# Relational graph convolution layer with highway gate over normalised node features

A Trainium2 kernel in Tile, and a series of changes to it. Each change is traced through the code, then its result is given.

The kernel normalises the node features and keeps them transposed as Strassen operands in `h_op`. For every step `s` (relation, root and gate weights) and block pair `i` it calls `product`, which forms seven half-size products. Within pairs of blocks, `First`, `Second`, `Third` and `Fifth` split some of these products once more. TensorE accumulates in PSUM tiles of the tags `ps`, `ps_n`, `ps_b` and `ps_q`, while VectorE and ScalarE form operand sums and evacuate results, and indirect DMAs move edge rows through DRAM. Tile generates the semaphores from tracked tile accesses and hands out slots per tag.

## The inputs

The reference program's inputs, by name, type and shape:

~~~text
x: float32 [1250, 1024]
src: int32 [20000]
dst: int32 [20000]
edge_type_8: int32 [20000]
L0_gnn_weight: float32 [8, 1024, 1024]
L0_gnn_root: float32 [1024, 1024]
L0_gnn_bias: float32 [1024]
L0_gnn_w_gate: float32 [2048, 1024]
L0_gnn_b_gate: float32 [1024]
~~~

## The kernel

This version passes the check below. Parts that the changes do not touch are left out, as marked.

~~~python
from contextlib import ExitStack
from itertools import zip_longest
import concourse.bass as bass
import concourse.tile as tile
from concourse import mybir
from concourse.masks import make_identity
from concourse._compat import with_exitstack
F32 = mybir.dt.float32
BF16 = mybir.dt.bfloat16
I32 = mybir.dt.int32
I16 = mybir.dt.int16
U16 = mybir.dt.uint16
AF = mybir.ActivationFunctionType
OP = mybir.AluOpType
AX = mybir.AxisListType
EPS = 1e-5
@with_exitstack
def tile_rgcn_highway(
    ctx: ExitStack,
    tc: tile.TileContext,
    x: bass.AP,
    src: bass.AP,
# ... lines 23 to 30 left out
):
# ... lines 32 to 35 left out
    P = 128
    N, D = x.shape
    R = weight.shape[0]
    E = src.shape[0]
    KC = D // P
    KQ = KC // 2
    Q = D // 2
    H = Q // 2
    ND = -(-N // P)
    NP = ND // 2
    NCH = -(-E // P)
    EL = E - (NCH - 1) * P
    G = 2
    R0 = (0, 5, R)
    K = ((28, 14, 13, 12, 11, 10, 9, 8, 7, 6), (20, 10, 8, 7, 7, 6, 5, 5, 4, 3))
    EARLY = 3
    SLOTS = max(max(k) for k in K)
    MORE = 4
    KEYS = ND * P
    NHI = G * ND
    FAR = 1 << 20
    CG = 4
    AT = 4
    GOT = 5
    UB = 4
    LATE = 4
    TICK = 9
    FIFTHS = (1, 4)
    IDLE = 12
    A11, A12, A22, S1, S2, S3, S4 = range(7)
    A21 = S3
    no_wait = mybir.DependencyQuery.ANY_SYNC
    def nrows(d):
        return min(P, N - d * P)
    def block(d):
        return slice(d * P, d * P + nrows(d))
    def nedges(c):
        return P if c < NCH - 1 else EL
    const = ctx.enter_context(tc.tile_pool(name="const", bufs=1))
    keep = ctx.enter_context(tc.tile_pool(name="keep", bufs=1))
    wpool = ctx.enter_context(tc.tile_pool(name="wpool", bufs=1))
    rows = ctx.enter_context(tc.tile_pool(name="rows", bufs=4))
    dram = ctx.enter_context(tc.tile_pool(name="dram", bufs=1, space=bass.MemoryType.DRAM))
    psum = ctx.enter_context(tc.tile_pool(name="psum", bufs=1, space=bass.MemoryType.PSUM))
    h_dram = dram.tile([N, D], F32, name="h_dram")
    u_dram = [dram.tile([N, D], F32, name=f"u_dram{g}") for g in range(G - 1)]
    hr_dram = dram.tile([N, D], F32, name="hr_dram")
    z_dram = dram.tile([N, D], F32, name="z_dram")
    xh_dram = dram.tile([N, D], F32, name="xh_dram")
    last_dram = dram.tile([N, D], F32, name="last_dram")
    keys_dram = dram.tile([NCH * P], I16, name="keys_dram")
    los_dram = dram.tile([NCH * P], I16, name="los_dram")
    y = [dram.tile([(R0[g + 1] - R0[g]) * N, D], F32, name=f"y{g}") for g in range(G)]
    table = dram.tile([G * KEYS * SLOTS, 1], I32, name="table")
    table_more = dram.tile([G * KEYS * MORE, 1], I32, name="table_more")
    edges_dram = dram.tile([3, P, NCH], F32, name="edges_dram")
    val_dram = dram.tile([G, KEYS], F32, name="val_dram")
    node_dram = [dram.tile([KEYS, 1], I32, name=f"node_dram{g}") for g in range(G)]
    narrow, kept = [False], []
    def bank():
        return psum.tile([P, 512], F32, name="ps", bufs=4)
    def sum_bank(odd):
        if odd:
            if not kept:
                kept.append(bank())
                nc.tensor.matmul(kept[0].rearrange("p (c k) -> p c k", c=CG), ident,
                                 ident[:, None, :].to_broadcast([P, CG, P]), start=True, stop=True)
            return kept[0]
        return psum.tile([P, CG, P], F32, name="ps_n", bufs=1).rearrange("p c k -> p (c k)")
    def lead():
        return psum.tile([P, 512], F32, name="ps_b", bufs=2)
    wbuf = [wpool.tile([P, KQ, Q], F32, name=f"w{i}") for i in range(9)]
    class Factors:
        def __init__(self, w, old=None):
            self.w, self.old = w, old
        def load(self, i, j, to, queue=None, k=slice(0, KQ)):
            queue = queue or (nc.scalar if self.old else nc.sync)
            queue.dma_start(to[:, k], self.w[i * Q + k.start * P:i * Q + k.stop * P,
                                             j * Q:(j + 1) * Q]
                            .rearrange("(k p) n -> p k n", p=P))
            return to
        def load_first(self, k=slice(0, KQ)):
            old = self.old
            if old is None:
                free = wbuf
                self.place = dict(b11=free[0], t3=free[1], b22=free[2], t1=free[3], t2=free[4],
                                  b21=free[5], t4=free[6])
                self.spare = free[7:]
            else:
                p = old.place
                self.place = dict(b11=old.spare[0], t3=old.spare[1], b22=p["b11"], t1=p["t1"],
                                  t2=p["t2"], b21=p["t3"], t4=p["b22"])
                self.spare = [p["b21"], p["t4"]]
            p = self.place
            self.of = {A11: p["b11"], A12: p["b21"], S4: p["b22"], S1: p["t1"], S2: p["t2"],
                       S3: p["t3"], A22: p["t4"]}
            self.load(0, 0, p["b11"], k=k)
        def load_next(self):
            self.load(0, 1, self.place["t3"], nc.sync)
        def load_b22(self):
            self.load(1, 1, self.place["b22"])
        def load_b21(self):
            self.load(1, 0, self.place["b21"])
        def make_t1(self, k=slice(0, KQ)):
            p = self.place
            nc.vector.tensor_sub(p["t1"][:, k], p["t3"][:, k], p["b11"][:, k])
        def make_t2(self, k=slice(0, KQ)):
            p = self.place
            nc.vector.tensor_sub(p["t2"][:, k], p["b22"][:, k], p["t1"][:, k])
        def make_t3(self):
            p = self.place
            nc.vector.tensor_sub(p["t3"], p["b22"], p["t3"])
        def make_t4(self):
            p = self.place
            nc.vector.tensor_sub(p["t4"], p["b21"], p["t2"])
    class Second:
        def __init__(self, f, i):
            b = f.place["b21"]
            f0, f1 = [t.rearrange("p k n -> p (k n)") for t in f.spare]
            self.b11, self.b12, self.b21, self.b22 = [
                b[:, k:k + 2, c:c + H] for k in (0, 2) for c in (0, H)]
            self.t1, self.t2, self.t3, self.t4 = [
                f0[:, k * Q:(k + 1) * Q].rearrange("p (k n) -> p k n", k=2) for k in range(4)]
            self.s1, self.s2, self.s3, self.s4 = [
                f1[:, k * H:(k + 1) * H].rearrange("p (k n) -> p k n", k=2) for k in range(4)]
            self.p1_p6, self.p5, self.p7 = f1[:, 2 * Q:3 * Q], f1[:, 3 * Q:3 * Q + H], \
                f1[:, 3 * Q + H:]
            self.a11, self.a12, self.a21, self.a22 = [
                h_op[i + o][:, A12, k:k + 2] for o in (0, 1) for k in (0, 2)]
        def right(self, k):
            to, a, b = ((self.t1, self.b12, self.b11), (self.t2, self.b22, self.t1),
                        (self.t3, self.b22, self.b12), (self.t4, self.b21, self.t2))[k]
            nc.vector.tensor_sub(to, a, b)
        def left(self):
            nc.vector.tensor_add(self.s1, self.a21, self.a22)
            nc.vector.tensor_sub(self.s2, self.s1, self.a11)
        def next_left(self):
            nc.vector.tensor_sub(self.s3, self.a11, self.a21)
            nc.vector.tensor_sub(self.s4, self.a12, self.s2)
        def add(self, p, a, b, fresh=False):
            for k in range(2):
                nc.tensor.matmul(p, a[:, k, :], b[:, k, :], start=(fresh and k == 0),
                                 stop=(k == 1), skip_group_check=True)
        def first(self):
            self.b, self.c = [bank()[:, :H] for _ in range(2)]
            self.add(self.b, self.a11, self.b11, True)
            nc.scalar.copy(self.p1_p6[:, :H], self.b)
            self.add(self.c, self.s1, self.t1, True)
            nc.scalar.copy(self.p5, self.c)
        def sixth(self):
            self.add(self.b, self.s2, self.t2)
            nc.scalar.copy(self.p1_p6[:, H:], self.b)
            self.add(self.c, self.s4, self.b22)
        def seventh(self):
            self.add(self.b, self.s3, self.t3)
            nc.scalar.copy(self.p7, self.b)
        def fourth(self):
            self.add(self.b, self.a22, self.t4)
        def second(self):
            self.a = bank()[:, :H]
            self.add(self.a, self.a12, self.b21, True)
        def to_first(self, to):
            nc.vector.tensor_add(to[:, :Q], to[:, :Q], self.p1_p6)
            nc.vector.tensor_add(to[:, H:Q], to[:, H:Q], self.c)
        def second_to_first(self, to):
            nc.vector.tensor_add(to[:, :H], to[:, :H], self.a)
        def to_second(self, to):
            nc.vector.tensor_add(to[:, H:Q], to[:, H:Q], self.p5)
            nc.vector.tensor_add(to[:, H:Q], to[:, H:Q], self.p7)
        def fourth_to_second(self, to):
            nc.vector.tensor_add(to[:, :H], to[:, :H], self.b)
    class Third:
# ... lines 208 to 214 left out
        def sums(self):
            nc.vector.tensor_add(self.s1, self.a21, self.a22)
            nc.vector.tensor_sub(self.t1, self.b12, self.b11)
            nc.vector.tensor_sub(self.s2, self.s1, self.a11)
            nc.vector.tensor_sub(self.t2, self.b22, self.t1)
        def next_sums(self):
            nc.vector.tensor_sub(self.s1, self.a11, self.a21)
            nc.vector.tensor_sub(self.t1, self.b22, self.b12)
            nc.vector.tensor_sub(self.s2, self.a12, self.s2)
            nc.vector.tensor_sub(self.t2, self.b21, self.t2)
        def hold(self):
            self.c0 = sum_bank(0)
            return self.c0
        def second(self, c):
            Second.add(self, c[:, :H], self.a12, self.b21)
        def first(self, p):
            self.b = psum.tile([P, CG, P], F32, name="ps_q", bufs=1).rearrange(
# ... lines 232 to 239 left out
        def last(self, c):
            Second.add(self, self.b, self.s1, self.t1)
            Second.add(self, self.c0[:, H:], self.s2, self.b22)
            Second.add(self, c[:, :H], self.a22, self.t2)
        def first_to(self, to):
            nc.vector.tensor_add(to, to, self.p)
            nc.vector.tensor_add(to[:, H:], to[:, H:], self.c)
        def fifth_to(self, to):
            nc.vector.tensor_add(to[:, H:], to[:, H:], self.c)
# ... lines 249 to 263 left out
        def sums(self):
            Third.sums(self)
        def next_sums(self):
            Third.next_sums(self)
# ... lines 268 to 285 left out
        def fifth_to(self):
            nc.vector.tensor_add(self.to1[:, H:], self.to1[:, H:], self.p5)
    class Fifth:
# ... lines 289 to 296 left out
        def sums(self):
            Third.sums(self)
        def next_sums(self):
            Third.next_sums(self)
        def begin(self):
            self.to0 = sum_bank(0)
            self.x = bank()[:, :H]
            Second.add(self, self.x, self.a11, self.b11, True)
            nc.scalar.copy(self.to0[:, :H], self.x)
        def second(self):
            Second.add(self, self.to0[:, :H], self.a12, self.b21)
# ... lines 308 to 320 left out
        def fifth_to(self):
            nc.vector.tensor_add(self.to1[:, H:], self.to1[:, H:], self.p5)
    def transposed(aop, part, of, n, relu=False):
        for half, to in enumerate(((A11, A12), (A21, A22))[part]):
            p = bank().rearrange("p (k f) -> p k f", k=KQ)
# ... lines 326 to 337 left out
    def in_halves(of, n, to):
        if n < P:
            nc.gpsimd.memset(to[n // 32 * 32:], 0.0)
        nc.scalar.copy(to.bitcast(U16)[:n].rearrange("p (h c) -> p h c", h=2),
                       of.bitcast(U16)[:n].rearrange("p (c h) -> p h c", h=2))
    def turned(of, to):
        nc.sync.dma_start_transpose(to.bitcast(U16).rearrange("p (c r) -> p c r", r=P),
                                    of.bitcast(U16))
# ... lines 346 to 353 left out
    def left(aop, parts=range(4)):
        for k in parts:
            to, add, a, b = ((S1, True, A21, A22), (S2, False, S1, A11), (S4, False, A12, S2),
                             (S3, False, A11, A21))[k]
            (nc.vector.tensor_add if add else nc.vector.tensor_sub)(aop[:, to], aop[:, a],
                                                                     aop[:, b])
    def product(aop, w, to, between=lambda j: None, last=None, pieces=1, whole=True,
# ... lines 361 to 364 left out
        step = [0]
        def add(b, i, fresh=False, at=slice(0, Q), ks=range(KQ)):
            for k in ks:
                nc.tensor.matmul(b[:, at], aop[:, i, k, :], w.of[i][:, k, at],
                                 start=(fresh and k == 0), stop=(k == KQ - 1),
                                 skip_group_check=True)
        def done():
            between(step[0])
            step[0] += 1
        def filled(name):
            if fill and name in fill and fill[name]():
                done()
                return True
            return False
        def p3():
            add(c, S4)
# ... lines 381 to 386 left out
        def p7():
            d = c21 if third is None else aside()
            add(b, S3)
            nc.scalar.copy(d, b)
            if root and head:
                between(TICK)
                root.late()
                nc.scalar.copy(c22, c)
                root.fifth_to()
            nc.vector.tensor_add(c22, c if lone else c22, d)
# ... lines 397 to 399 left out
        def held(name):
            if name not in own:
                return bank()
            return psum.tile([P, CG, P], F32, name=name, bufs=1).rearrange("p c k -> p (c k)")
        def p2(a=None):
            if a is None:
                a = held("ps_q")
                add(a, A12, True)
            else:
# ... lines 409 to 411 left out
        def p1():
            if first is None:
                b = lead()
                add(b, A11, True)
            else:
                b = first.late() if head else first.to1
            if root and head:
                root.sums()
                first.fifth_to()
            nc.scalar.copy(c11, b)
            if root and head:
                root.second()
            done()
            filled("first")
            return b
        def p5(c=None):
            if root:
                c = root.to1
            elif c is None:
                c = inner.hold() if inner and inner.holds else \
                    sum_bank(odd) if narrow[0] else held("ps_n")
                add(c, S1, True)
            else:
                add(c, S1, ks=range(KQ // 2, KQ))
            if not lone:
                nc.scalar.copy(c22, c)
            done()
            filled("fifth")
            return c
        if root and head:
            root.begin()
            c = root.to0
            if inner:
                inner.c0 = c
            b = p1()
        elif first and head and early is None and "first" not in fill:
            c = inner.hold() if inner else sum_bank(odd) if narrow[0] else bank()
            add(c, S1, True, ks=range(KQ // 2))
            b = p1()
            p5(c)
        elif first and head:
            c = p5()
            b = p1()
# ... lines 455 to 460 left out
        add(b, S2)
        nc.scalar.copy(c12, b)
        done()
        if root and head:
            root.early()
            root.next_sums()
        if not filled("sixth") and root and head:
            done()
        if lone:
            a = held("ps_q")
            add(a, A12, True, ks=range(KQ // 2))
            p7()
            p2(a)
        elif whole and not third:
            p3()
            d = p7()
            if not second:
                p2()
        else:
            def then():
                inner.then(c)
                done()
                filled("third")
            if early and inner:
                then()
            d = p7()
            if third:
                last(d, 0)
            if not inner:
                p3()
            elif not early and not head:
                then()
        if early:
            early()
        if lone:
            add(b, A22)
            nc.scalar.copy(c21, b)
            done()
            p3()
        elif pieces == 1:
# ... lines 501 to 503 left out
            else:
                nc.scalar.copy(c21, b)
        else:
            for j in reversed(range(pieces)):
                at = slice(j * Q // pieces, (j + 1) * Q // pieces)
                b = bank()
                add(b, A22, True, at)
                last(b[:, at], at.start, d[:, at])
        if not lone:
            done()
            filled("fourth")
    mats = [weight[r] for r in range(R)] + [root, w_gate[D:, :], w_gate[:D, :]]
    ROOT = R
    NM = len(mats)
    fac = []
    for w in mats:
        fac.append(Factors(w, fac[-1] if fac else None))
    def paired(s, i):
        return s > 0 and i < NP // 2 * 2
    def thirds(s):
        return s > EARLY
    def firsts(s):
        return s > 0
    def fifths(s):
        return FIFTHS[0] <= s <= FIFTHS[1]
    waiting, waiting_third, waiting_first, waiting_fifth = {}, {}, {}, {}
    at_call = [0, 0]
    def next_first(s, i):
        if firsts(s) and i == 1:
            return s, 2
        if firsts(s + 1) and i == NP - 1 and s + 1 < NM - 1:
            return s + 1, 0
        return None
    def step(s, i, between=lambda j: None, second=None):
        two = paired(s, i)
        narrow[0] = fifths(s)
        if not narrow[0]:
            kept.clear()
        if (s, i) == (NM - 2, NP - 1):
            t = [h_op[k][:, S2:S3 + 1].rearrange("p a k f -> p (a k f)") for k in (2, 3)]
        else:
            t = [rows.tile([P, D], F32, name="row") for _ in range(2)]
        if two and i == 2:
            t.reverse()
        if two and i % 2 == 0:
            waiting[i] = Second(fac[s], i), t[0]
            if fifths(s):
                waiting_fifth[s, i] = Fifth(fac[s], i, room, p5_room)
        def put(i, part, t):
            d = i + part * NP
            n = nrows(d)
            at = slice(d * P, d * P + n)
            if s >= ROOT:
                to = (hr_dram, z_dram)[s - ROOT][at, :]
            else:
                g = max(k for k in range(G) if R0[k] <= s)
                o = (s - R0[g]) * N + d * P
                to = y[g][o:o + n, :]
            nc.sync.dma_start(to, t[:n])
        def beside(j):
            at_call[:] = i, j
            new = fac[s + 1]
            if i == 0 and s > 0 and j == 1:
                fac[s].make_t4()
            if two and i == 0:
                sums(j)
            if two and i % 2 == 0 and j == 3:
                if not root:
                    waiting_first[s, i].fifth_to()
                if i == 0:
                    waiting[0][0].left()
                if q:
                    q.sums()
            if q and i % 2 and j == 1:
                q.next_sums()
                q.first_to(to[:, Q:])
            if q and i % 2 and j == 3:
                q.fifth_to(t[0][:, Q:])
            if coming and (i > 1 or not q) and j == 2:
                first_sums()
            if two and (i, j) == (1, 6):
                Second(fac[s], 2).left()
                Second(fac[s], 2).next_left()
            if (s, i, j) == (0, 0, 3) or (s > 0 and (i, j) == (3, int(thirds(s) or fifths(s)))):
                new.load_first()
            if (s, i, j) == (0, 0, 3) or (s > 0 and (i, j) == (3, 2)):
                new.load_next()
            if i == NP - 1:
                if j == 0:
                    new.load_b22()
# ... lines 594 to 597 left out
                elif j == 4:
                    new.make_t2()
                elif j == 5 and not coming:
                    new.make_t3()
                elif j == 6 and coming:
                    new.make_t3()
            between(j)
        def sums(j):
            e = waiting[0][0]
            for k in {2: (0, 1), 5: (2, 3)}.get(j, ()) if s > EARLY else (j,) if j < 4 else ():
                e.right(k)
            if j == (5 if s > EARLY else 4):
                e.next_left()
        coming = next_first(s, i)
        root = waiting_fifth.get((s, i - i % 2)) if two else None
        def first_sums():
            waiting_first[coming] = First(fac[coming[0]], coming[1], room, p5_room)
            waiting_first[coming].sums()
        def early():
            waiting_first[coming].early()
            waiting_first[coming].next_sums()
        fill = {}
        q = None
        if two:
            e, to = waiting[i - i % 2]
            if thirds(s):
                if i % 2 == 0:
                    waiting_third[i] = Third(fac[s], i, room)
                q = waiting_third[i - i % 2]
                q.holds = i % 2 == 0
                def then(c):
                    q.last(c)
# ... lines 630 to 673 left out
            else:
                fill = dict(first=lambda: (root and e.fourth(), e.to_second(t[0]),
                                           e.fourth_to_second(t[0]), 0)[-1],
                            sixth=lambda: (e.second(), True),
                            seventh=lambda: (e.second_to_first(to), put(i - 1, 0, to), 0)[-1])
        product(h_op[i], fac[s], t, between=beside, whole=not two, fill=fill, second=second,
                inner=q, first=waiting_first.get((s, i - i % 2)) if two else None,
                head=i % 2 == 0, lone=i == NP - 1, odd=int(i % 2 or i == NP - 1), root=root,
                early=early if coming else None, own=("ps_q",) if s > EARLY and not two else ())
        for part in range(2):
            if part or not two or i % 2:
                put(i, part, t[part])
    steps = iter([(s, i) for s in range(NM - 1) for i in range(NP)])
    ident = const.tile([P, P], F32, name="ident")
    make_identity(nc, ident)
    for _ in range(IDLE - CG):
        nc.tensor.matmul(bank()[:, :P], ident, ident, start=True, stop=True)
    nc.tensor.matmul(sum_bank(0).rearrange("p (c k) -> p c k", c=CG), ident,
                     ident[:, None, :].to_broadcast([P, CG, P]), start=True, stop=True)
    eps = const.tile([P, 1], F32, name="eps")
    nc.gpsimd.memset(eps, EPS)
    node = const.tile([P, G, ND], I32, name="node")
    node_key = const.tile([P, G, ND], I32, name="node_key")
    idx = const.tile([P, G, ND, SLOTS], I32, name="idx")
    rcp = const.tile([P, ND, R], F32, name="rcp")
    w_of = const.tile([P, G, ND, SLOTS], F32, name="w_of")
    most = const.tile([P, 2], F32, name="most")
    ids = const.tile([P, ND], I32, name="ids")
    pos_i = const.tile([P, G, ND], I32, name="pos_i")
    n_pass = const.tile([1, 1], I32, name="n_pass")
    n_over = const.tile([1, 1], I32, name="n_over")
    apart = const.tile([P, 1], F32, name="apart")
    h_op = [keep.tile([P, 7, KQ, P], F32, name=f"h_op{i}") for i in range(NP)]
    def rows_of(to, of, at, op=OP.bypass):
        nc.gpsimd.indirect_dma_start(
            out=to, out_offset=None, in_=of,
            in_offset=bass.IndirectOffsetOnAxis(ap=at, axis=0), compute_op=op)
# ... lines 711 to 716 left out
    def slot_rows(g, of, to):
        for d in range(ND):
            rows_of(to[:, d, :], of, node_key[:, g, d:d + 1])
    def slot_weights(g, at, w, t, drc):
        n = at.shape[2]
        for r in range(R0[g], R0[g + 1]):
# ... lines 723 to 726 left out
            nc.vector.scalar_tensor_tensor(to, at, float((r - R0[g]) * N),
                                           by[:, :, None].to_broadcast([P, ND, n]),
                                           op0=OP.is_ge, op1=OP.mult)
            if r > R0[g]:
# ... lines 731 to 743 left out
    def rows_and_weights(g):
        for d in range(ND):
            ins = nc.gpsimd.indirect_dma_start(
                out=node_dram[g][:, :],
                out_offset=bass.IndirectOffsetOnAxis(ap=pos_i[:, g, d:d + 1], axis=0),
                in_=ids[:, d:d + 1], in_offset=None,
                bounds_check=KEYS - 1, oob_is_err=False)
            tc.declare_no_dep(ins.ins, query=no_wait, group="nodes", reason="places differ")
            tc.add_to_no_dep_group("nodes", ins.ins)
# ... lines 753 to 763 left out
    room_all = keep.tile([P, 4 * H + 4 * P], F32, name="inner")
    room = [room_all[:, a:a + 2 * n].rearrange("p (k n) -> p k n", k=2)
            for a, n in ((0, H), (2 * H, H), (4 * H, P), (4 * H + 2 * P, P))]
    p5_room = keep.tile([P, H], F32, name="inner4")
    with ExitStack() as early:
        ix1 = early.enter_context(tc.tile_pool(name="ix1", bufs=1))
        xpool = early.enter_context(tc.tile_pool(name="xpool", bufs=3))
        first_part = early.enter_context(ExitStack())
        def load_x(i, part, t=None, pieces=1):
            d = i + part * NP
            n = nrows(d)
            if t is None:
                t = xpool.tile([P, D], F32, name="xt")
# ... lines 777 to 780 left out
        def scratch(i, part):
            return h_op[i][:, 2 * part:2 * part + 2].rearrange("p a k f -> p (a k f)")
        class Normed:
            def __init__(self, d, xt, ht):
                self.d, self.n, self.xt, self.ht = d, nrows(d), xt, ht
                self.st = xpool.tile([P, 2, 6], F32, name="st")
                self.mv, self.sd, self.rs, self.less = [
                    xpool.tile([P, w], F32, name=name)
                    for name, w in (("mv", 2), ("sd", 1), ("rs", 1), ("less", 1))]
            def stats(self, j):
                n = self.n
                nc.vector.bn_stats(self.st[:n, j, :], self.xt[:n, j * Q:(j + 1) * Q])
            def spread(self):
                n = self.n
                nc.vector.bn_aggr(self.mv[:n], self.st[:n].rearrange("p a b -> p (a b)"))
                nc.scalar.activation(self.sd[:n], self.mv[:n, 1:2], AF.Sqrt, bias=eps[:n])
            def scale(self):
                n = self.n
                nc.vector.reciprocal(self.rs[:n], self.sd[:n])
                nc.vector.scalar_tensor_tensor(self.less[:n], self.mv[:n, 0:1], -1.0, self.rs[:n],
                                               op0=OP.mult, op1=OP.mult)
# ... lines 802 to 814 left out
            def store(self):
                at = slice(self.d * P, self.d * P + self.n)
                nc.sync.dma_start(h_dram[at, :], self.ht[:self.n])
# ... lines 818 to 833 left out
        def factored(i, blocks):
            for part in range(2):
                transposed(h_op[i], part, blocks[part].ht, blocks[part].n)
        warm = xpool.tile([P, 1], F32, name="warm")
# ... lines 838 to 847 left out
        ix0 = first_part.enter_context(tc.tile_pool(name="ix0", bufs=1))
        far = ix0.tile([P, G * ND * SLOTS // 4], I32, name="far")
# ... lines 850 to 852 left out
        for name, of, pad in (("dst", dst, G * KEYS), ("typ", etype, R), ("src", src, 0)):
            t = ix0.tile([P, 2, P], I32, name=f"e_{name}")
# ... lines 855 to 887 left out
        key_col = ix1.tile([P, NCH], F32, name="key_col")
        row_col = ix1.tile([P, NCH], I32, name="row_col")
        rank = ix1.tile([P, NCH], F32, name="rank")
        lo_col = ix1.tile([P, NCH], F32, name="lo_col")
        hi_col = ix1.tile([P, NCH], F32, name="hi_col")
        first = ix1.tile([P, NCH], F32, name="first")
        io = ix1.tile([P, P], F32, name="io")
        pid = ix1.tile([P, 1], F32, name="pid")
        ids_f = ix1.tile([P, ND], F32, name="ids_f")
        io_b = ix1.tile([P, P], BF16, name="io_b")
        before = ix1.tile([P, P], F32, name="before")
        runs = ix1.tile([P, NHI], F32, name="runs")
        base = ix1.tile([P, NCH], F32, name="base")
        at_i = ix1.tile([P, NCH], I32, name="at_i")
        q_bank = psum.tile([P, CG, P], F32, name="ps_q", bufs=1).rearrange("p c k -> p (c k)")
        def columns():
# ... lines 904 to 906 left out
            for name in ("dst", "typ", "src"):
                f[name] = ix0.tile([P, 2, P], F32, name=f"f_{name}")
                nc.vector.tensor_copy(f[name], ed[name])
            late = ix0.tile([P, 2, P], F32, name="late")
# ... lines 911 to 914 left out
            key = ix0.tile([P, 2, P], F32, name="key")
            nc.vector.scalar_tensor_tensor(key, late, float(KEYS), f["dst"],
                                           op0=OP.mult, op1=OP.add)
            key_i = ix0.tile([P, 2, P], I32, name="key_i")
            nc.vector.tensor_copy(key_i, key)
            lo_i = ix0.tile([P, 2, P], I32, name="lo_i")
            nc.vector.tensor_single_scalar(lo_i, key_i, P - 1, op=OP.bitwise_and)
            for to, of, name in ((keys_dram, key_i, "key_h"), (los_dram, lo_i, "lo_h")):
                half = ix0.tile([P, 2, P], I16, name=name)
# ... lines 924 to 928 left out
            row = ix0.tile([P, 2, P], F32, name="row")
# ... lines 930 to 946 left out
            kcol_i = ix0.tile([P, NCH], I32, name="kcol_i")
            nc.vector.tensor_copy(kcol_i, key_col)
            part_i = ix0.tile([P, NCH], I32, name="part_i")
# ... lines 950 to 964 left out
        def scatter():
            if placed:
# ... lines 967 to 970 left out
                for c in range(c0, c1):
                    n = nedges(c)
                    ins = nc.gpsimd.indirect_dma_start(
                        out=table[:, :],
                        out_offset=bass.IndirectOffsetOnAxis(ap=at_i[:n, c:c + 1], axis=0),
                        in_=row_col[:n, c:c + 1], in_offset=None,
                        bounds_check=G * KEYS * SLOTS - 1, oob_is_err=False)
                    tc.declare_no_dep(ins.ins, query=no_wait, group="scatter", reason="each edge has its own slot")
                    tc.add_to_no_dep_group("scatter", ins.ins)
        def slots(ix):
            now = {}
            RING = 3 * CG
            seen = ix.tile([P, RING, NHI], F32, name="seen", bufs=1)
            nc.vector.memset(seen[:, RING - 1, :], 0.0)
            ng = -(-NCH // CG)
            counted = q_bank[:, H:H + CG * NHI].rearrange("p (c b) -> p c b", b=NHI)
            looked = q_bank[:, H + CG * NHI:H + 3 * CG * NHI].rearrange(
                "p (c a b) -> p c a b", a=2, b=NHI)
            def chunks(j):
                return range(j * CG, min(j * CG + CG, NCH))
            def one_hots(j):
                c0, c1 = j * CG, chunks(j)[-1] + 1
                m = c1 - c0
                is_lo = ix.tile([P, CG, P], BF16, name="is_lo")
# ... lines 995 to 997 left out
                is_at = ix.tile([P, CG, NHI], BF16, name="is_at", bufs=4)
                nc.vector.tensor_tensor(is_at[:, :m, :],
                                        hi_col[:, c0:c1, None].to_broadcast([P, m, NHI]),
                                        io[:, None, :NHI].to_broadcast([P, m, NHI]),
                                        op=OP.is_equal)
                now[j].update(is_lo=is_lo, is_at=is_at)
            def count(j):
                m, o = len(chunks(j)), now[j]
                for i in range(m):
                    nc.tensor.matmul(counted[:, i:m, :], o["is_lo"][:, i, :],
                                     o["is_at"][:, i:i + 1, :].to_broadcast([P, m - i, NHI]),
                                     start=(i == 0), stop=(i == m - 1), skip_group_check=True)
            def add_counts(j):
                cs = chunks(j)
                m, k = len(cs), (cs[0] - 1) % RING
                at = slice(cs[0] % RING, cs[0] % RING + m)
                nc.vector.tensor_add(seen[:, at, :],
                                     seen[:, k:k + 1, :].to_broadcast([P, m, NHI]),
                                     counted[:, :m, :])
                if j == ng - 1:
                    nc.vector.tensor_copy(runs, seen[:, cs[-1] % RING, :])
            def load_keys(j):
                c0, m = j * CG, len(chunks(j))
                for name, of, bufs in (("k_bc", keys_dram, 5), ("l_bc", los_dram, 3)):
                    t = now.setdefault(j, {})[name] = ix.tile([P, CG, P], I16, name=name,
                                                              bufs=bufs)
                    nc.sync.dma_start(t[:, :m, :].rearrange("p c e -> p (c e)"),
                                      of[None, c0 * P:(c0 + m) * P].to_broadcast([P, m * P]))
            def parts_seen(j):
                m = len(chunks(j))
                k = (j * CG - 1) % RING
                return [(0, k, 1), (1, 0, m - 1)] if k == RING - 1 else [(0, k, m)]
            def as_bf16(j):
                s_b = now[j]["s_b"] = ix.tile([P, CG, 2, NHI], BF16, name="s_b", bufs=3)
                for to, k, n in parts_seen(j):
                    if n:
                        nc.scalar.copy(s_b[:, to:to + n, 0], seen[:, k:k + n])
            def residue(j):
                s_b = now[j]["s_b"]
                for to, k, n in parts_seen(j):
                    if n:
                        nc.vector.tensor_sub(s_b[:, to:to + n, 1], seen[:, k:k + n],
                                             s_b[:, to:to + n, 0])
            def to_los(j):
                m, o = len(chunks(j)), now[j]
                to_lo = o["to_lo"] = ix.tile([P, CG, P], BF16, name="to_lo", bufs=4)
                nc.vector.tensor_scalar(to_lo[:, :m, :], o["l_bc"][:, :m, :], pid, None,
                                        op0=OP.is_equal)
            def look(j):
                cs, o = chunks(j), now[j]
                m = len(cs)
                for i in range(m):
                    nc.tensor.matmul(looked[:, i].rearrange("p a b -> p (a b)"),
                                     o["to_lo"][:, i, :],
                                     o["s_b"][:, i].rearrange("p a b -> p (a b)"),
                                     start=True, stop=True)
            def pick(j):
                m, o = len(chunks(j)), now[j]
                own = ix.tile([P, CG, 2, NHI], F32, name="own", bufs=1)
                nc.vector.tensor_tensor(
                    own[:, :m], looked[:, :m],
                    o["is_at"][:, :m, None, :].to_broadcast([P, m, 2, NHI]), op=OP.mult)
                o["own"] = own
            def place(j):
# ... lines 1062 to 1065 left out
                for i, c in enumerate(cs):
                    junk = ix.tile([P, P], F32, name="junk", bufs=1)
                    nc.vector.scalar_tensor_tensor(junk, o["k_bc"][:, i, :], key_col[:, c:c + 1],
                                                   before, op0=OP.is_equal, op1=OP.mult,
                                                   accum_out=rank[:, c:c + 1])
                if j % AT == AT - 1 or j == ng - 1:
                    to_table(j // AT * AT * CG, c0 + m)
            def to_table(c0, c1):
                at = slice(c0, c1)
                m = c1 - c0
                nc.vector.tensor_add(rank[:, at], rank[:, at], base[:, at])
                over = ix1.tile([P, AT * CG], F32, name="over", bufs=2)
                nc.vector.tensor_single_scalar(over[:, :m], rank[:, at], float(SLOTS), op=OP.is_ge)
                where = ix1.tile([P, AT * CG], F32, name="where", bufs=2)
                nc.vector.tensor_add(where[:, :m], first[:, at], rank[:, at])
                for c in range(c0, c1, CG):
                    placed.append((c, min(c + CG, c1), c0, over, where))
            load_keys(0)
            for j in range(ng + 3):
# ... lines 1085 to 1093 left out
        def order():
            with tc.tile_pool(name="sort", bufs=1) as sp:
                val = sp.tile([P, NHI], F32, name="val")
# ... lines 1097 to 1100 left out
                v_bc = sp.tile([P, G, KEYS], F32, name="v_bc")
# ... lines 1102 to 1104 left out
                one = sp.tile([P, 1], F32, name="one")
# ... lines 1106 to 1110 left out
                pos = sp.tile([P, NHI], F32, name="pos")
                def places(g):
                    for d in range(ND):
                        c = g * ND + d
                        junk = sp.tile([P, KEYS], BF16, name="junk")
# ... lines 1116 to 1127 left out
        HEAVY = True
        def turn(i, blocks, second, *of):
            def flat(t):
                return t.rearrange("p a k f -> p (a k f)")
# ... lines 1132 to 1140 left out
        def norms():
# ... lines 1142 to 1200 left out
            for part in range(2):
                ht = xpool.tile([P, D], F32, name="xt") if part else \
# ... lines 1203 to 1221 left out
        def index():
            yield from columns()
            first_part.close()
            with tc.tile_pool(name="ix", bufs=2) as ix:
# ... lines 1226 to 1246 left out
    with ExitStack() as edges_part:
        gpool = edges_part.enter_context(tc.tile_pool(name="gpool", bufs=GOT))
        upool = edges_part.enter_context(tc.tile_pool(name="upool", bufs=UB))
        small = edges_part.enter_context(tc.tile_pool(name="small", bufs=1))
        drc = small.tile([P, ND], F32, name="drc")
        fresh = [GOT]
        def got():
            t = gpool.tile([P, D], F32, name="got")
# ... lines 1255 to 1258 left out
        def weights(g):
            t_w = got()[:, :ND * SLOTS].rearrange("p (d k) -> p d k", k=SLOTS)
            yield from slot_weights(g, idx[:, g], w_of[:, g], t_w, drc)
        def counts(g):
            t = got()
            yield from slot_counts(
                g, idx[:, g], t[:, :ND * SLOTS].rearrange("p (d k) -> p d k", k=SLOTS),
                t[:, ND * SLOTS:ND * (SLOTS + R + 1)].rearrange("p (d r) -> p d r", r=R + 1), rcp)
        def as_reciprocals():
            nc.vector.tensor_scalar_max(rcp, rcp, 1.0)
            nc.vector.reciprocal(rcp, rcp)
# ... lines 1270 to 1279 left out
        def new_u(d):
            return upool.tile([P, D], F32, name="u")
# ... lines 1282 to 1312 left out
        def u_back(g):
            def to(d, u):
                n = nrows(d)
                to_rows(u_dram[g][:, :], u[:n], node[:n, g, d:d + 1], f"u{g}")
            return to
# ... lines 1318 to 1329 left out
        def passes_needed():
# ... lines 1331 to 1342 left out
            beyond = const.tile([1, 1], F32, name="beyond")
            largest(most[:, 1:2], beyond)
            nc.vector.tensor_single_scalar(beyond, beyond, 0.0, op=OP.is_gt)
            beyond_i = const.tile([1, 1], I32, name="beyond_i")
            nc.vector.tensor_copy(beyond_i, beyond)
            nc.vector.tensor_max(n_pass, n_over, beyond_i)
        def largest(of, to):
            p = bank()
            nc.tensor.transpose(p[:1, :P], of, ident)
            nc.vector.reduce_max(to, p[:1, :P], axis=AX.X)
        def passes_over():
            top = const.tile([1, 1], F32, name="top")
            largest(most[:, 0:1], top)
            nc.vector.tensor_scalar(top, top, float(MORE - 1 - SLOTS), 0.0, op0=OP.add, op1=OP.max)
            top_i = const.tile([1, 1], I32, name="top_i")
# ... lines 1358 to 1389 left out
                def part_of(n):
                    used[0] += n
                    return scratch[:, used[0] - n:used[0]]
# ... lines 1393 to 1425 left out
            def next(self):
                nc.vector.tensor_single_scalar(self.done, self.done, float(-MORE), op=OP.add)
# ... lines 1428 to 1441 left out
        def on(j):
            next(ready, None)
# ... lines 1444 to 1451 left out
        def with_ready(e):
            for _ in e:
                next(ready, None)
                yield
# ... lines 1456 to 1460 left out
        with tc.If(passes > 0):
            def further(g, d, ks, at, w):
                n = nrows(d)
                u = upool.tile([P, D], F32, name="u")
# ... lines 1465 to 1485 left out
        LG = G - 1
        HELD = 4
        def to_last(d, u):
            n = nrows(d)
            nc.sync.dma_start(last_dram[d * P:d * P + n, :], u[:n])
# ... lines 1491 to 1502 left out
        def pair(i):
            return [(part, 2 * i + part, nrows(2 * i + part)) for part in range(2)]
        hs, xhs, adds, outs = {}, {}, [], []
        def scatter_outs():
            while outs:
                d, t = outs.pop(0)
                n = nrows(d)
                to_rows(out, t[:n], node[:n, LG, d:d + 1], "out")
        PIECES = ((2, Q), (4, H), (4, 0))
        piece_at = small.tile([P, len(PIECES)], I32, name="piece_at")
# ... lines 1513 to 1521 left out
        def gate_bias(i):
            for part, d, n in pair(i):
                nc.sync.dma_start(place_of("z", i, part)[:n],
                                  b_gate[None, :].to_broadcast([n, D]))
# ... lines 1526 to 1564 left out
        def with_hr(d):
            return 0 < d < HELD
        def first_hr(d, u):
            n = nrows(d)
            rows_of(u[:n], hr_dram[:, :], node[:n, LG, d:d + 1], OP.add)
        def keep_u(d, u):
            us[d] = u
# ... lines 1572 to 1586 left out
        for i in range(NP):
            t = [rows.tile([P, D], F32, name="row") for _ in range(2)]
# ... lines 1589 to 1629 left out
            def finish_last(of, c0, more=None):
                finish(1, of, c0, more)
                if more is not None:
                    scatter_piece(c0, t[1])
# ... lines 1634 to 1644 left out
_INS = ["x", "src", "dst", "edge_type_8", "L0_gnn_weight", "L0_gnn_root", "L0_gnn_bias",
        "L0_gnn_w_gate", "L0_gnn_b_gate"]
def kernel(**inputs):
# ... lines 1648 to 1652 left out
    for name in _INS:
        a = _np.ascontiguousarray(inputs[name])
        arrays[f"in_{name}_dram"] = a
        args.append(nc.dram_tensor(f"in_{name}_dram", a.shape, mybir.dt.from_np(a.dtype),
                                   kind="ExternalInput").ap())
    args.append(nc.dram_tensor("out_0_dram", inputs["x"].shape, F32, kind="ExternalOutput").ap())
# ... lines 1659 to 1663 left out
~~~

## The check

Each version is built for the chip and then run in the instruction-level simulator with its race detector on. The run must end, and the outputs must be finite and agree with the reference within bounds. A version can fail by a data race (a PSUM bank conflict among them), a semaphore race, a deadlock, NaN or inf, wrong values, a read of memory that it has not written, or a refusal by the build. The simulator fills memory that was never written with NaN and refuses most reads of bytes that still belong to an earlier tile. Tile gives a tile its slot at its first write; tiles of one tag take their slots in the order in which the code first writes them, while other ready work may be reordered; a deadlock over slots is found when the kernel is built.

## Change 1, to the kernel above

~~~diff
--- before.py
+++ after.py
@@ -60,6 +60,7 @@
     UB = 4
     LATE = 4
     TICK = 9
+    LEFTS_AT = 6
     FIFTHS = (1, 4)
     IDLE = 12
     A11, A12, A22, S1, S2, S3, S4 = range(7)
@@ -89,17 +90,21 @@
     table = dram.tile([G * KEYS * SLOTS, 1], I32, name="table")
     table_more = dram.tile([G * KEYS * MORE, 1], I32, name="table_more")
     edges_dram = dram.tile([3, P, NCH], F32, name="edges_dram")
+    lefts_dram = dram.tile([2, P, 4 * H], F32, name="lefts_dram")
     val_dram = dram.tile([G, KEYS], F32, name="val_dram")
     node_dram = [dram.tile([KEYS, 1], I32, name=f"node_dram{g}") for g in range(G)]
     narrow, kept = [False], []
     def bank():
         return psum.tile([P, 512], F32, name="ps", bufs=4)
+    def touch(b):
+        of = ident.bitcast(BF16)[:, :P]
+        nc.tensor.matmul(b.rearrange("p (c k) -> p c k", c=CG), of,
+                         of[:, None, :].to_broadcast([P, CG, P]), start=True, stop=True)
     def sum_bank(odd):
         if odd:
             if not kept:
                 kept.append(bank())
-                nc.tensor.matmul(kept[0].rearrange("p (c k) -> p c k", c=CG), ident,
-                                 ident[:, None, :].to_broadcast([P, CG, P]), start=True, stop=True)
+                touch(kept[0])
             return kept[0]
         return psum.tile([P, CG, P], F32, name="ps_n", bufs=1).rearrange("p c k -> p (c k)")
     def lead():
@@ -158,6 +163,7 @@
                 f0[:, k * Q:(k + 1) * Q].rearrange("p (k n) -> p k n", k=2) for k in range(4)]
             self.s1, self.s2, self.s3, self.s4 = [
                 f1[:, k * H:(k + 1) * H].rearrange("p (k n) -> p k n", k=2) for k in range(4)]
+            self.i, self.s_all = i, f1[:, :4 * H]
             self.p1_p6, self.p5, self.p7 = f1[:, 2 * Q:3 * Q], f1[:, 3 * Q:3 * Q + H], \
                 f1[:, 3 * Q + H:]
             self.a11, self.a12, self.a21, self.a22 = [
@@ -166,6 +172,14 @@
             to, a, b = ((self.t1, self.b12, self.b11), (self.t2, self.b22, self.t1),
                         (self.t3, self.b22, self.b12), (self.t4, self.b21, self.t2))[k]
             nc.vector.tensor_sub(to, a, b)
+        def lefts(self):
+            return self.s_all, lefts_dram[self.i // 2]
+        def keep_lefts(self):
+            s, of = self.lefts()
+            nc.sync.dma_start(of, s)
+        def load_lefts(self):
+            s, of = self.lefts()
+            nc.sync.dma_start(s, of)
         def left(self):
             nc.vector.tensor_add(self.s1, self.a21, self.a22)
             nc.vector.tensor_sub(self.s2, self.s1, self.a11)
@@ -524,8 +538,8 @@
         return s > EARLY
     def firsts(s):
         return s > 0
-    def fifths(s):
-        return FIFTHS[0] <= s <= FIFTHS[1]
+    def fifths(s, i=0):
+        return s >= FIFTHS[0] and (s <= FIFTHS[1] or i < 2)
     waiting, waiting_third, waiting_first, waiting_fifth = {}, {}, {}, {}
     at_call = [0, 0]
     def next_first(s, i):
@@ -536,7 +550,7 @@
         return None
     def step(s, i, between=lambda j: None, second=None):
         two = paired(s, i)
-        narrow[0] = fifths(s)
+        narrow[0] = fifths(s, i)
         if not narrow[0]:
             kept.clear()
         if (s, i) == (NM - 2, NP - 1):
@@ -547,7 +561,7 @@
             t.reverse()
         if two and i % 2 == 0:
             waiting[i] = Second(fac[s], i), t[0]
-            if fifths(s):
+            if fifths(s, i):
                 waiting_fifth[s, i] = Fifth(fac[s], i, room, p5_room)
         def put(i, part, t):
             d = i + part * NP
@@ -570,7 +584,7 @@
             if two and i % 2 == 0 and j == 3:
                 if not root:
                     waiting_first[s, i].fifth_to()
-                if i == 0:
+                if i == 0 and s == 1:
                     waiting[0][0].left()
                 if q:
                     q.sums()
@@ -581,9 +595,14 @@
                 q.fifth_to(t[0][:, Q:])
             if coming and (i > 1 or not q) and j == 2:
                 first_sums()
-            if two and (i, j) == (1, 6):
+            if two and (i, j) == (1, 6) and s == 1:
                 Second(fac[s], 2).left()
                 Second(fac[s], 2).next_left()
+                Second(fac[s], 2).keep_lefts()
+            if two and s > 1 and (i, j) == (0, 0):
+                waiting[0][0].load_lefts()
+            if two and s > 1 and (i, j) == (1, LEFTS_AT):
+                Second(fac[s], 2).load_lefts()
             if (s, i, j) == (0, 0, 3) or (s > 0 and (i, j) == (3, int(thirds(s) or fifths(s)))):
                 new.load_first()
             if (s, i, j) == (0, 0, 3) or (s > 0 and (i, j) == (3, 2)):
@@ -606,8 +625,9 @@
             e = waiting[0][0]
             for k in {2: (0, 1), 5: (2, 3)}.get(j, ()) if s > EARLY else (j,) if j < 4 else ():
                 e.right(k)
-            if j == (5 if s > EARLY else 4):
+            if s == 1 and j == 4:
                 e.next_left()
+                e.keep_lefts()
         coming = next_first(s, i)
         root = waiting_fifth.get((s, i - i % 2)) if two else None
         def first_sums():
@@ -686,10 +706,9 @@
     steps = iter([(s, i) for s in range(NM - 1) for i in range(NP)])
     ident = const.tile([P, P], F32, name="ident")
     make_identity(nc, ident)
-    for _ in range(IDLE - CG):
+    touch(sum_bank(0))
+    for _ in range(IDLE - 1):
         nc.tensor.matmul(bank()[:, :P], ident, ident, start=True, stop=True)
-    nc.tensor.matmul(sum_bank(0).rearrange("p (c k) -> p c k", c=CG), ident,
-                     ident[:, None, :].to_broadcast([P, CG, P]), start=True, stop=True)
     eps = const.tile([P, 1], F32, name="eps")
     nc.gpsimd.memset(eps, EPS)
     node = const.tile([P, G, ND], I32, name="node")
@@ -1031,7 +1050,7 @@
                 s_b = now[j]["s_b"] = ix.tile([P, CG, 2, NHI], BF16, name="s_b", bufs=3)
                 for to, k, n in parts_seen(j):
                     if n:
-                        nc.scalar.copy(s_b[:, to:to + n, 0], seen[:, k:k + n])
+                        nc.vector.tensor_copy(s_b[:, to:to + n, 0], seen[:, k:k + n])
             def residue(j):
                 s_b = now[j]["s_b"]
                 for to, k, n in parts_seen(j):
~~~

The change computes `Second`'s left sums once, keeps them in `lefts_dram` for reloading, extends `Fifth` to the first pair of later steps, and primes banks through a BF16 `touch`. Two things are to be checked: whether `load_lefts` fills `s_all` with the right pair's sums between its old and new readers, and whether `to0` and `kept[0]` have written-bits set wherever later `Fifth` objects seed them.

In step 1, `left()` runs for pair 0 at tick 3, and `next_left()` precedes `keep_lefts()` at tick 4. Pair 2's three calls stand together at (1, 6). `s_all` is 4 * H = 1024 columns, exactly `s1` to `s4`, and `p1_p6` begins at column 1024. `self.i // 2` selects entry 0 or 1. The inputs are `A12` slices of `h_op`, the same in every step. Pair 2's load stands at tick 6, where its sums were computed before, so it falls between the same readers. Pair 0's load stands at tick 0, before tick 3, when `f1` is only the previous factor's finished `t4`. The Trainium skill's page "DMA: Bandwidth & Descriptors" says that a shared queue does not order two DMAs; Tile's tracked dependence on `lefts_dram` does.

`touch` writes 4 × 128 = 512 columns on 128 partitions with start=True. `kept[0]` receives it whenever the list is empty: in step 1, and again after the clears at (5, 2) and later. `ps_n` receives it first of all. From step 5 the second pair's `inner.hold()` tile opens with `add(c, S1, True)`, also 512 columns wide. Seeds therefore lie on set bits.

Verdict: it passes the check.

Result: the version passed the check.

## Change 2, to the kernel above

~~~diff
--- before.py
+++ after.py
@@ -428,8 +428,7 @@
             if root:
                 c = root.to1
             elif c is None:
-                c = inner.hold() if inner and inner.holds else \
-                    sum_bank(odd) if narrow[0] else held("ps_n")
+                c = inner.hold() if inner and inner.holds else sum_bank(odd)
                 add(c, S1, True)
             else:
                 add(c, S1, ks=range(KQ // 2, KQ))
@@ -445,7 +444,7 @@
                 inner.c0 = c
             b = p1()
         elif first and head and early is None and "first" not in fill:
-            c = inner.hold() if inner else sum_bank(odd) if narrow[0] else bank()
+            c = inner.hold() if inner else sum_bank(odd)
             add(c, S1, True, ks=range(KQ // 2))
             b = p1()
             p5(c)
~~~

The change makes the plain `p5` sum, and the early-started one in `product`, take `sum_bank(odd)` outside narrow steps too, in place of an ordinary `bank()`. Two things are to be checked: whether a `kept[0]` made in step 0's last product is still a valid bank for `Fifth` in step 1, and whether the single `ps_n` slot is freed before each even product writes it.

In step 0 `fifths(0)` is false, so each `step` call clears `kept`. Product (0, 4) has `odd` 1: its `p5` appends a `bank()`, covers 4 × 128 = 512 columns with the identity matmul, then runs `add(c, S1, True)` over the same 512. At (1, 0) `narrow[0]` is true, nothing is cleared, and `sum_bank(1)` returns that same tile. Tile releases a tile only after all its accessors, so the slot stays with it. The later `add(c, S4)` clears no bits, and by the Trainium skill's page "PSUM — Partial Sum Buffer" engine copies do not change them, so `Fifth` seeds onto set bits. The odd sum took one `ps` tile before too, and `kept[0]` was already held in the same way from (1, 4) to (2, 0).

In the products that `step` calls, plain even sums occur outside narrow steps only at (0, 0) and (0, 2). From step 5 the even heads have an `inner`, hence `inner.hold()`, and i = 4 counts as odd. Up to the last `step` call, the tenants of `ps_n` are thus the warm-up tile, (0, 0), (0, 2), then as before `to0` and, from step 5, the `inner.hold()` tiles. In step 0 no `root` or `inner` keeps `c`, so the last access to each of the two new tenants lies in its own product, ahead of the next tenant's first write.

Verdict: it passes the check.

Result: the version passed the check.

## Change 3, to the kernel above

~~~diff
--- before.py
+++ after.py
@@ -96,11 +96,7 @@
         return psum.tile([P, 512], F32, name="ps", bufs=4)
     def sum_bank(odd):
         if odd:
-            if not kept:
-                kept.append(bank())
-                nc.tensor.matmul(kept[0].rearrange("p (c k) -> p c k", c=CG), ident,
-                                 ident[:, None, :].to_broadcast([P, CG, P]), start=True, stop=True)
-            return kept[0]
+            return bank()
         return psum.tile([P, CG, P], F32, name="ps_n", bufs=1).rearrange("p c k -> p (c k)")
     def lead():
         return psum.tile([P, 512], F32, name="ps_b", bufs=2)
~~~

The change makes `sum_bank(1)` return a new `bank()` on every call, without the identity matmul over all columns and without keeping the bank in `kept`. Two things are to be checked: whether the written-bits of every column seeded by a copy in `Fifth`'s `to1` are set before matmuls accumulate there, and whether four `ps` slots suffice in first-write order while `to1` is held.

In a pair's odd product `p5` returns `c = root.to1`. In steps 1 to 3 there is no `inner`, so `p3` follows `p7` and issues `add(c, S4)` over 512 columns without start. In the head product `fifth_to` has left a VectorE sum in `to1[:, H:]`. The Trainium skill's page "PSUM — Partial Sum Buffer" states that such writes leave the written-bits alone and that a matmul without the flag overwrites where a bit is clear.

Wherever no matmul has written `to1` before, the bits are thus the previous tenant's. `x` in `Fifth` and `b`, `c`, `a` in `Second` are `bank()[:, :H]` tiles opened with start: each clears the whole bank's bits and sets columns 0 to 255 only. Two pairs open eight of these per step on four slots, and no printed line now primes `to1` or steers it off the slots they leave. There `p3` replaces the sum in columns 256 to 511.

Slots are no obstacle: `kept[0]` held one throughout steps 1 to 4, while a `to1` holds one for its pair only. The build has no objection, the results stay finite, and the output is wrong.

Verdict: it gives wrong values.

Result: the version gave wrong values.

~~~text
output 0 (1250, 1024): relative error 1.496e-01 (under 2e-2 is asked for); farthest at (420, 897): -3.8518459796905518 for 5.741631984710693
~~~
